# A change to a kernel

A Trainium2 kernel in Tile for eight cores. Each change is traced through the code before it is run; then its result is given, and at the end why.

## The inputs

From the reference program:

~~~python
kernel_name = 'mk_conv_seq_d2_conv_nchw512_367a32'
~~~

The reference program's inputs, by name, type and shape, before any split over the cores:

~~~text
x: bfloat16 [8, 512, 32, 32]
L0_conv_gn1_scale: bfloat16 [512]
L0_conv_gn1_bias: bfloat16 [512]
L0_conv_w_qkv: bfloat16 [1536, 512]
L0_conv_b_qkv: bfloat16 [1536]
L0_conv_w_proj: bfloat16 [512, 512]
L0_conv_b_proj: bfloat16 [512]
L0_conv_gn2_scale: bfloat16 [512]
L0_conv_gn2_bias: bfloat16 [512]
L1_conv_v_qkv: bfloat16 [1536, 512]
L1_conv_g_qkv: bfloat16 [1536]
L1_conv_v_out: bfloat16 [512, 512]
L1_conv_g_out: bfloat16 [512]
~~~

## The kernel

This version passes the check below.

~~~python
import ml_dtypes
import numpy as np
from concourse import mybir
from concourse.libnrt import (
    PhysicalAddress,
    get_dma_mask_from_physical,
    logical_to_physical_core_id,
)
import concourse.bass as bass
BF = mybir.dt.bfloat16
F32 = mybir.dt.float32
I32 = mybir.dt.int32
ACTF = mybir.ActivationFunctionType
ALU = mybir.AluOpType
AX = mybir.AxisListType
ENG = mybir.EngineType
GROUPS8 = [list(range(8))]
RT2 = 2.0 ** -0.5
ALL = ("core_a", "core_b", "hbm")
QB = 2
ZLO, ZHI = 1e-30, 1e30
def input_shard_spec():
    return {
        "x": (ALL, None, None, None),
        "L0_conv_w_proj": (ALL, None),
        "L1_conv_v_out": (ALL, None),
        "L1_conv_g_out": (ALL,),
    }
def kernel(tc, ins, outs):
    nc = tc.nc
    te, ve, se, ge, sy = nc.tensor, nc.vector, nc.scalar, nc.gpsimd, nc.sync
    out = outs[0]
    se.preload_act_table_set("natural_log_exp_and_others")
    ident_d = nc.inline_tensor(np.eye(128, dtype=ml_dtypes.bfloat16), "ident_c")
    bd = np.kron(np.eye(8), np.full((16, 16), 1.0 / 16.0)).astype(np.float32)
    bd_d = nc.inline_tensor(bd, "bdiag_c")
    from contextlib import ExitStack
    st = ExitStack()
    cp = st.enter_context(tc.sbuf_pool(name="persist", bufs=1))
    ps = st.enter_context(tc.psum_pool(name="psum", bufs=1))
    def ps_s(shape=(128, 2, 512), dt=F32, name="pss"):
        return ps.tile(list(shape), dt, name=name, tag="S", bufs=3)
    def ps_mm(shape=(128, 512), dt=F32, name="psmm"):
        return ps.tile(list(shape), dt, name=name, tag="mm", bufs=2)
    xb = cp.tile([128, 4, 1024], BF, name="xb")
    xv = ins["x"][:, :, :, :].rearrange("b (m p) h w -> p (b m) (h w)", p=128)
    wn = cp.tile([128, 4, 3, 512], BF, name="wn", tag="P", bufs=4)
    wv = ins["L0_conv_w_qkv"][:, :].rearrange(
        "(p two s j) c -> two p j s c", two=2, s=3, j=64
    )
    prow = cp.tile([20, 128], BF, name="prow")
    prow2 = cp.tile([25, 128], BF, name="prow2")
    ge.memset(prow2[:], 0.0)
    def rows(eng, t, name, off, n):
        eng.dma_start(out=t[off : off + n, :], in_=ins[name][:].rearrange("(m p) -> m p", p=128))
    def load_wn(eng, p):
        for two in range(2):
            eng.dma_start(out=wn[two * 64 : two * 64 + 64, p], in_=wv[two, p])
    ident = cp.tile([128, 128], BF, name="ident")
    sy.dma_start(out=xb[:, 0], in_=xv[:, 0])
    se.dma_start(out=ident[:], in_=ident_d[:, :])
    sy.dma_start(out=xb[:, 1], in_=xv[:, 1])
    rows(se, prow, "L0_conv_gn1_scale", 0, 4)
    sy.dma_start(out=xb[:, 2], in_=xv[:, 2])
    rows(se, prow, "L0_conv_gn1_bias", 4, 4)
    sy.dma_start(out=xb[:, 3], in_=xv[:, 3])
    bqv = ins["L0_conv_b_qkv"][:].rearrange("(p two s j) -> two p s j", two=2, s=3, j=64)
    for two in range(2):
        se.dma_start(out=prow[8:20, two * 64 : two * 64 + 64], in_=bqv[two])
    bdiag = cp.tile([128, 128], F32, name="bdiag")
    ge.dma_start(out=bdiag[:], in_=bd_d[:, :])
    load_wn(sy, 0)
    rows(ge, prow2, "L0_conv_b_proj", 0, 4)
    rows(ge, prow2, "L0_conv_gn2_scale", 4, 4)
    rows(ge, prow2, "L0_conv_gn2_bias", 8, 4)
    rows(ge, prow2, "L1_conv_g_qkv", 12, 12)
    ge.dma_start(out=prow2[24:25, 0:64], in_=ins["L1_conv_g_out"][:].rearrange("(a p) -> a p", a=1))
    for p in range(1, 4):
        load_wn(sy, p)
    vq = cp.tile([128, 12, 512], BF, name="vq", tag="vq")
    vqd = ins["L1_conv_v_qkv"][:, :].rearrange("(t p) c -> p t c", p=128)
    for q in range(3):
        sy.dma_start(out=vq[:, 4 * q : 4 * q + 4], in_=vqd[:, 4 * q : 4 * q + 4])
    vo = cp.tile([64, 512], BF, name="vo")
    sy.dma_start(out=vo[:], in_=ins["L1_conv_v_out"][:, :])
    wp = cp.tile([64, 512], BF, name="wp")
    sy.dma_start(out=wp[:], in_=ins["L0_conv_w_proj"][:, :])
    vsl = cp.tile([128, 12, 64], BF, name="vsl")
    pid = sy.partition_id()
    with nc.allow_non_contiguous_dma("column share"):
        sy.dma_start(out=vsl[:], in_=vqd[:, :, bass.ds(pid * 64, 64)])
    eps = cp.tile([128, 1], F32, name="eps")
    ge.memset(eps[:], 1e-5)
    tiny = cp.tile([128, 1], F32, name="tiny")
    ge.memset(tiny[:], 1e-30)
    ones = cp.tile([128, 128], BF, name="ones")
    ge.memset(ones[:], 1.0)
    man = [tc.manual_schedule(engines={ENG.PE})]
    man[0].__enter__()
    def remanual(*engs):
        man[0].__exit__(None, None, None)
        man[0] = tc.manual_schedule(engines=set(engs))
        man[0].__enter__()
    wT = cp.tile([128, 2, 4, 4, 128], BF, name="wT", tag="wT")
    wvT = cp.tile([128, 4, 512], BF, name="wvT", tag="wvT")
    def tr_qk(p):
        pt = ps_mm((128, 2, 4, 128), BF, "ptw")
        for s in (1, 0):
            for k in range(4):
                te.transpose(pt[:, s, k], wn[:, p, s, k * 128 : k * 128 + 128], ident[:])
        (se.copy if p == 3 else ve.tensor_copy)(wT[:, 0:2, p], pt[:])
    def tr_v23():
        pt = ps_mm((128, 2, 4, 128), BF, "ptw")
        for i in range(2):
            for k in range(4):
                te.transpose(pt[:, i, k], wn[:, 2 + i, 2, k * 128 : k * 128 + 128], ident[:])
        for i in range(2):
            ve.tensor_copy(wvT[:, :, (2 + i) * 128 : (3 + i) * 128], pt[:, i])
    wz = cp.tile([128, 512], BF, name="wz")
    ve.memset(wz[:], 0.0)
    def warm(n):
        pw = ps_mm(name="pwarm")
        for _ in range(n):
            te.matmul(pw[:], wz[:, 0:128], wz[:], start=True, stop=True)
    warm(12)
    def tr_pre(p):
        pt = ps_s((128, 4, 4, 128), BF, "ptpre")
        for s in (1, 0, 2):
            for k in range(4):
                te.transpose(pt[:, s, k], wn[:, p, s, k * 128 : k * 128 + 128], ident[:])
        se.copy(wT[:, 0:2, p], pt[:, 0:2])
        return lambda: ve.tensor_copy(wvT[:, :, p * 128 : p * 128 + 128], pt[:, 2])
    prm = cp.tile([128, 20], F32, name="prm")
    ptp = ps_mm((128, 20), BF, "ptprm")
    te.transpose(ptp[:], prow[:], ident[0:20, 0:20])
    wv_evac = [tr_pre(0)]
    prm2 = cp.tile([128, 25], F32, name="prm2")
    def tr_prm2():
        ptp = ps_mm((128, 25), BF, "ptprm")
        te.transpose(ptp[:], prow2[:], ident[0:25, 0:25])
        ve.tensor_copy(prm2[:], ptp[:])
    def add_beta2():
        for m in range(4):
            ge.tensor_scalar(xb[:, m], xb[:, m], prm2[:, 8 + m : 9 + m], None, op0=ALU.add)
    def bq(p, s):
        return prm[:, 8 + 3 * p + s : 9 + 3 * p + s]
    def gn_sums(pg, s_, q_=None):
        te.matmul(
            pg[:].rearrange("p m s -> p (m s)"), bdiag[:], s_[:].rearrange("p m s -> p (m s)"),
            start=True, stop=(q_ is None),
        )
        if q_ is not None:
            te.matmul(pg[:, :, 1], bdiag[:], q_[:], start=False, stop=True)
    def gn_affine(pg, n, gamma, beta, tag, shift=None):
        mu = cp.tile([128, 4], F32, name="mu" + tag)
        rs = cp.tile([128, 4], F32, name="rs" + tag)
        m2 = cp.tile([128, 4], F32, name="m2" + tag)
        a = cp.tile([128, 4], F32, name="ga" + tag)
        b = cp.tile([128, 4], F32, name="gb" + tag)
        mg = cp.tile([128, 4], F32, name="mg" + tag)
        with tc.high_priority():
            ve.tensor_scalar(mu[:], pg[:, :, 0], 1.0 / n, None, op0=ALU.mult)
            ve.tensor_mul(m2[:], pg[:, :, 0], mu[:])
            ve.tensor_sub(rs[:], pg[:, :, 1], m2[:])
            se.activation(rs[:], rs[:], ACTF.Ln, bias=eps[:], scale=1.0 / n)
            se.activation(rs[:], rs[:], ACTF.Exp, scale=-0.5)
            if shift is not None:
                ve.tensor_sub(mu[:], mu[:], shift)
            ve.scalar_tensor_tensor(mg[:], mu[:], -1.0, gamma, op0=ALU.mult, op1=ALU.mult)
            if beta is not None:
                ve.tensor_mul(b[:], mg[:], rs[:])
                ve.tensor_mul(a[:], rs[:], gamma)
                ve.tensor_add(b[:], b[:], beta)
            else:
                ve.tensor_mul(a[:], rs[:], gamma)
                ve.tensor_mul(b[:], mg[:], rs[:])
        return a, b, mu
    st2 = cp.tile([128, 4, 2], F32, name="st2a")
    sq2 = cp.tile([128, 4], F32, name="sq2a")
    ge.memset(sq2[:], 0.0)
    bst = cp.tile([128, 4, 2, 6], F32, name="bsta")
    junk = cp.tile([128, 1024], BF, name="junk", tag="aT")
    se.activation(junk[:], xb[:, 1], ACTF.Copy, scale=1.0 / 1024, accum_out=st2[:, 1, 0:1])
    se.activation(junk[:], xb[:, 1], ACTF.Square, scale=1.0 / 32, accum_out=st2[:, 1, 1:2])
    for m in (0, 2, 3):
        for h in range(2):
            ve.bn_stats(bst[:, m, h], xb[:, m, h * 512 : h * 512 + 512])
        ve.bn_aggr(st2[:, m], bst[:, m].rearrange("p a b -> p (a b)"))
        ve.tensor_mul(sq2[:, m : m + 1], st2[:, m, 0:1], st2[:, m, 0:1])
    ve.tensor_copy(prm[:], ptp[:])
    pg1 = ps_mm((128, 4, 2), F32, "pg")
    gn_sums(pg1, st2, sq2)
    a1, b1, _ = gn_affine(pg1, 1, prm[:, 0:4], prm[:, 4:8], "1")
    warm(3)
    wv_evac.append(tr_pre(1))
    hn = cp.tile([128, 4, 1024], BF, name="hn", tag="hn")
    for h in range(2):
        for m in (3, 0, 1, 2):
            hs = slice(h * 512, h * 512 + 512)
            if m == 3:
                se.activation(hn[:, m, hs], xb[:, m, hs], ACTF.Identity, bias=b1[:, m : m + 1], scale=a1[:, m : m + 1])
            else:
                ve.tensor_scalar(
                    hn[:, m, hs], xb[:, m, hs], a1[:, m : m + 1], b1[:, m : m + 1], op0=ALU.mult, op1=ALU.add
                )
    qk = cp.tile([128, 2, 4, 1024], BF, name="qk", tag="qk")
    V = cp.tile([128, 8, 8, 65], BF, name="V")
    ge.memset(V[:, :, :, 64:65], 1.0)
    aT = cp.tile([128, 8, 512], BF, name="aT", tag="aT")
    ac = cp.tile([128, 4, 1024], BF, name="ac", tag="ac")
    zall = cp.tile([128, 2, 8, 4], F32, name="zall")
    def proj_qk(s, p, h, act=False):
        pm = ps_mm()
        for k in (0, 1, 2, 3):
            te.matmul(
                pm[:], wT[:, s, p, k], hn[:, k, h * 512 : h * 512 + 512],
                start=(k == 0), stop=(k == 3),
            )
        dst = qk[:, s, p, h * 512 : h * 512 + 512]
        if act:
            se.activation(dst, pm[:], ACTF.Identity, bias=bq(p, s))
        else:
            ve.tensor_scalar(dst, pm[:], bq(p, s), None, op0=ALU.add)
    def proj_v(stile):
        pm = ps_mm()
        for k in range(4):
            te.matmul(
                pm[:], hn[:, k, stile * 128 : stile * 128 + 128], wvT[:, k],
                start=(k == 0), stop=(k == 3),
            )
        ve.tensor_copy(V[:, stile, :, 0:64], pm[:].rearrange("p (h j) -> p h j", j=64))
    Pt = {}
    def unit(half, p, s8):
        if s8 == 0:
            Pt[half, p] = cp.tile([128, 8, 2, 512], BF, name="P", tag="P", bufs=4)
        P = Pt[half, p]
        hs = slice(half * 512, half * 512 + 512)
        S = ps_s()
        for hd in range(2):
            pr = slice(hd * 64, hd * 64 + 64)
            te.matmul(
                S[:, hd], qk[pr, 1, p, s8 * 128 : s8 * 128 + 128], qk[pr, 0, p, hs],
                start=True, stop=True,
            )
        se.activation(P[:, s8], S[:], ACTF.Exp, scale=0.125)
    def attn_v(half, p, hd):
        P = Pt[half, p]
        h = 2 * p + hd
        av = ps_mm((128, 4, 65), name="av")
        for tt in range(4):
            for s8 in range(8):
                te.matmul(
                    av[:, tt], P[:, s8, hd, tt * 128 : tt * 128 + 128], V[:, s8, h],
                    start=(s8 == 0), stop=(s8 == 7),
                )
        ve.reciprocal(zall[:, half, h], av[:, :, 64])
        ve.tensor_mul(
            aT[:, half * 4 : half * 4 + 4, h * 64 : h * 64 + 64],
            av[:, :, 0:64],
            zall[:, half, h].unsqueeze(2).broadcast_to([128, 4, 64]),
        )
    def a_tr(half, p):
        pt = ps_mm((128, 4, 128), BF, "pta")
        for i in range(4):
            te.transpose(pt[:, i], aT[:, half * 4 + i, p * 128 : p * 128 + 128], ident[:])
        ve.tensor_scalar(
            ac[:, p, half * 512 : half * 512 + 512], pt[:].rearrange("p a b -> p (a b)"),
            bq(p, 2), None, op0=ALU.add,
        )
    every = cp.tile([128, 4, 4, 512], BF, name="every")
    def wcol(kind, k, m):
        return every[:, kind, k, m * 128 : m * 128 + 128]
    o1 = cp.tile([128, 4, 512], BF, name="o1")
    bst2 = cp.tile([128, 4, 2, 6], F32, name="bstb")
    st20 = cp.tile([128, 4, 2], F32, name="st20")
    st2t = cp.tile([128, 4, 2], F32, name="st2t")
    mv4 = [cp.tile([128, 4, 2], F32, name=f"mv4{h}") for h in range(2)]
    def proj_mm(pm, half, m, ks):
        for k in ks:
            te.matmul(
                pm, wcol(3, k, m), ac[:, k, half * 512 : half * 512 + 512],
                start=(k == 0), stop=(k == 3),
            )
    def st_first():
        ve.tensor_add(st20[:, :, 0], mv4[0][:, :, 0], prm2[:, 0:4])
        ve.tensor_mul(st20[:, :, 1], st20[:, :, 0], st20[:, :, 0])
        ve.tensor_add(st20[:, :, 1], st20[:, :, 1], mv4[0][:, :, 1])
    def proj_h0(m):
        pm = ps_mm()
        proj_mm(pm[:], 0, m, range(4))
        ve.bn_stats(bst2[:, m, 0], pm[:])
        ve.tensor_copy(o1[:, m], pm[:])
        ve.bn_aggr(mv4[0][:, m], bst2[:, m, 0])
        if m == 3:
            st_first()
    jk = cp.tile([128, 512], BF, name="junk2")
    own = cp.tile([128, 4, 4, 64], BF, name="own", tag="own")
    rw = cp.tile([128, 13], F32, name="rw")
    rw2 = cp.tile([128, 12], F32, name="rw2")
    rqk = cp.tile([128, 4], F32, name="rqk")
    vsg = cp.tile([128, 12, 64], BF, name="vsg")
    vsa = cp.tile([128, 4, 64], BF, name="vsa")
    ss = cp.tile([128, 13], F32, name="ssw")
    ge.memset(ss[:], 1.0)
    sqw = cp.tile([128, 4, 512], F32, name="sqw", tag="ac")
    bstw = cp.tile([128, 4, 6], F32, name="bstw")
    mvw = cp.tile([128, 4, 2], F32, name="mvw")
    def fold_st(q):
        v, n, k = (vq[:, 4 * q : 4 * q + 4], 128, 4) if q < 3 else (vo[:].unsqueeze(1), 64, 1)
        t = sqw[0:n, 0:k]
        ge.tensor_tensor(t, v, v, op=ALU.mult)
        w = 256
        while w > 1:
            ge.tensor_tensor(t[:, :, 0:w], t[:, :, 0:w], t[:, :, w : 2 * w], op=ALU.add)
            w //= 2
        ge.tensor_tensor(ss[0:n, 4 * q : 4 * q + k].unsqueeze(2), t[:, :, 0:1], t[:, :, 1:2], op=ALU.add)
    def fold_sd(t):
        ve.bn_stats(bstw[:, t], vq[:, 8 + t])
        ve.bn_aggr(mvw[:, t], bstw[:, t])
    def fold_prep():
        ve.tensor_mul(ss[:, 8:12], mvw[:, :, 0], mvw[:, :, 0])
        ve.tensor_add(ss[:, 8:12], ss[:, 8:12], mvw[:, :, 1])
        ve.tensor_scalar(ss[:, 8:12], ss[:, 8:12], 512.0, None, op0=ALU.mult)
        se.activation(rw[:], ss[:], ACTF.Ln)
        se.activation(rw[:], rw[:], ACTF.Exp, scale=-0.5)
        ve.tensor_mul(rw[:], rw[:], prm2[:, 12:25])
        ve.tensor_scalar(vo[:], vo[:], rw[0:64, 12:13], None, op0=ALU.mult)
        ve.tensor_mul(rw2[:], rw[:, 0:12], rw[:, 0:12])
        ve.tensor_mul(rqk[:], rw[:, 0:4], rw[:, 4:8])
        ve.tensor_mul(vsa[:], vsl[:, 0:4], rqk[:].unsqueeze(2).broadcast_to([128, 4, 64]))
        ge.tensor_mul(vsg[:], vsl[:], rw2[:].unsqueeze(2).broadcast_to([128, 12, 64]))
    woT = cp.tile([128, 4, 64], BF, name="woT")
    def fold_tr():
        pt = ps_mm((128, 2, 4, 64), BF, "ptf")
        for k in range(4):
            te.transpose(pt[:, 0, k], vo[:, k * 128 : k * 128 + 128], ident[0:64, 0:64])
            te.transpose(pt[:, 1, k], wp[:, k * 128 : k * 128 + 128], ident[0:64, 0:64])
        ve.tensor_mul(woT[:], pt[:, 0], rw[:, 8:12].unsqueeze(2).broadcast_to([128, 4, 64]))
        ve.tensor_copy(own[:, 3], pt[:, 1])
    def fold_ab():
        pm = ps_mm((128, 2, 4, 64), name="pab")
        for k in range(4):
            ks = slice(k * 128, k * 128 + 128)
            for o in range(4):
                te.matmul(pm[:, 0, k], vq[:, 4 + o, ks], vsa[:, o], start=(o == 0), stop=(o == 3))
        for k in range(4):
            ks = slice(k * 128, k * 128 + 128)
            for o in range(4):
                te.matmul(pm[:, 1, k], vq[:, 8 + o, ks], woT[:, o], start=(o == 0), stop=(o == 3))
        ve.tensor_copy(own[:, 0:2], pm[:])
    def fold_g():
        pm = ps_mm((128, 4, 64), name="pgg")
        for k in range(4):
            ks = slice(k * 128, k * 128 + 128)
            for i, o in enumerate(range(12)):
                te.matmul(pm[:, k], vq[:, o, ks], vsg[:, o], start=(i == 0), stop=(i == 11))
        ve.tensor_copy(own[:, 2], pm[:])
    def fold_gather():
        with tc.collective(replica_groups=GROUPS8, shared_outs=[every[:]], sems=1) as cc:
            (recv,) = cc.sems
            for q in range(2):
                cc.remote_dma_broadcast_einops(
                    every[:, 2 * q : 2 * q + 2].rearrange("p a k (r j) -> p (a k) r j", r=8),
                    own[:, 2 * q : 2 * q + 2].rearrange("p a k j -> p (a k) j"),
                    remote_sem=recv, repeat="R p f j -> S p f R j",
                )
            cc.wait_inc(recv, 32, acquire=[every[:]])
        for k in range(3):
            ve.tensor_scalar(
                every[:, 2, k, 128 * k + 128 :], every[:, 2, k, 128 * k + 128 :], 2.0, None, op0=ALU.mult
            )
    F = {i: [] for i in range(8)}
    def add(i, cost, fn, *a):
        F[i].append((cost, lambda: fn(*a)))
    def qk_(i, s, p, h):
        add(i, 1.05, proj_qk, s, p, h)
    def v_(i, s8):
        add(i, 1.05, proj_v, s8)
    def st_(i, *ts):
        for t in ts:
            add(i, 0.0, fold_st, t)
    def av_(i, h, p, hd):
        add(i, 1.05, attn_v, h, p, hd)
    def at_(i, h, p):
        add(i, 0.27, a_tr, h, p)
    def pj_(i, m):
        add(i, 1.05, proj_h0, m)
    qk_(0, 1, 0, 1)
    qk_(0, 1, 1, 0)
    add(0, 0.54, tr_v23)
    qk_(0, 0, 1, 0)
    qk_(0, 1, 1, 1)
    add(0, 0.54, tr_qk, 2)
    v_(0, 0)
    v_(0, 1)
    add(0, 0.54, tr_qk, 3)
    v_(0, 2)
    add(0, 0.1, tr_prm2)
    qk_(1, 1, 2, 0)
    qk_(1, 0, 2, 0)
    st_(1, 0, 1, 3)
    qk_(1, 1, 2, 1)
    v_(1, 3)
    v_(1, 4)
    qk_(2, 1, 3, 0)
    for t in range(4):
        add(2, 0.0, fold_sd, t)
    qk_(2, 0, 3, 0)
    v_(2, 5)
    qk_(2, 1, 3, 1)
    v_(2, 6)
    v_(3, 7)
    add(3, 0.0, fold_prep)
    qk_(3, 0, 0, 1)
    av_(3, 0, 0, 0)
    add(3, 0.3, fold_tr)
    av_(3, 0, 0, 1)
    add(3, 1.2, fold_ab)
    add(3, 1.8, fold_g)
    at_(3, 0, 0)
    add(3, 0.0, fold_gather)
    add(3, 0.0, add_beta2)
    qk_(4, 0, 1, 1)
    av_(4, 0, 1, 0)
    av_(4, 0, 1, 1)
    qk_(4, 0, 2, 1)
    at_(4, 0, 1)
    av_(5, 0, 2, 0)
    av_(5, 0, 2, 1)
    qk_(5, 0, 3, 1)
    at_(5, 0, 2)
    av_(5, 0, 3, 0)
    av_(5, 0, 3, 1)
    av_(6, 1, 0, 0)
    at_(6, 0, 3)
    av_(6, 1, 0, 1)
    pj_(6, 0)
    av_(6, 1, 1, 0)
    at_(6, 1, 0)
    av_(6, 1, 1, 1)
    pj_(6, 1)
    av_(7, 1, 2, 0)
    at_(7, 1, 1)
    av_(7, 1, 2, 1)
    pj_(7, 2)
    at_(7, 1, 2)
    pj_(7, 3)
    remanual(ENG.PE, ENG.Activation, ENG.Pool)
    proj_qk(1, 0, 0)
    proj_qk(0, 0, 0, act=True)
    for fn in wv_evac:
        fn()
    blocks = [(h, p) for h in range(2) for p in range(4)]
    seq = [(i, s8) for i in range(8) for s8 in range(8)]
    flat = []
    for i in range(8):
        tot = sum(c for c, _ in F[i])
        cum = 0.0
        for c, fn in F[i]:
            cum += c
            flat.append((8 * i + 8 * cum / tot, i, fn, c))
    j = 0
    for b in range(0, 64, QB):
        bl = seq[b : b + QB]
        while j < len(flat) and flat[j][1] < bl[-1][0]:
            flat[j][2]()
            j += 1
        for i, s8 in bl:
            unit(*blocks[i], s8)
        got = 0.0
        while j < len(flat) and flat[j][0] <= b + QB + 0.5:
            flat[j][2]()
            got += flat[j][3]
            j += 1
            if 0.05 < flat[j - 1][3] < 0.6 and got > 1.0:
                break
    while j < len(flat):
        flat[j][2]()
        j += 1
    remanual(ENG.PE)
    pjt = []
    pj = []
    def pj_new():
        pjt.append(ps_s(name="pj"))
        pj.append(pjt[-1][:, 0])
    for m in range(2):
        pj_new()
        proj_mm(pj[m], 1, m, range(3))
    attn_v(1, 3, 0)
    attn_v(1, 3, 1)
    pj_new()
    proj_mm(pj[2], 1, 2, range(3))
    a_tr(1, 3)
    okh = cp.tile([128, 64], F32, name="okh")
    ve.tensor_scalar(okh[:], zall[:].rearrange("p a b c -> p (a b c)"), ZHI, None, op0=ALU.is_le)
    okl = cp.tile([128, 64], F32, name="okl")
    okn = cp.tile([128, 1], F32, name="okn")
    ve.scalar_tensor_tensor(
        okl[:], zall[:].rearrange("p a b c -> p (a b c)"), ZLO, okh[:], op0=ALU.is_ge, op1=ALU.mult,
        accum_out=okn[:],
    )
    okb = cp.tile([128, 1], BF, name="okb")
    ve.tensor_copy(okb[:], okn[:])
    pj.append(ps_mm(name="pj3")[:])
    proj_mm(pj[3], 1, 3, range(3))
    bad = cp.tile([1, 1], I32, name="bad")
    pok = ps_mm((1, 1), F32, "pok")
    te.matmul(pok[:], okb[:], ones[:, 0:1], start=True, stop=True)
    ve.tensor_scalar(bad[:], pok[:], 8191.5, None, op0=ALU.is_lt)
    for m in range(4):
        proj_mm(pj[m], 1, m, (3,))
    rbad = nc.values_load(bad[:], min_val=0, max_val=1,
                          skip_runtime_bounds_check_because="the flag comes from a comparison, so it is 0 or 1")
    warm(6)
    t1 = cp.tile([128, 4, 512], BF, name="t1", tag="wvT")
    s0 = cp.tile([128, 1], F32, name="s0")
    q0 = cp.tile([128, 1], F32, name="q0")
    se.activation(t1[:, 0], pj[0], ACTF.Copy, accum_out=s0[:])
    se.activation(jk[:], pj[0], ACTF.Square, scale=512.0 ** -0.5, accum_out=q0[:])
    for m in range(1, 4):
        ve.bn_stats(bst2[:, m, 1], pj[m])
        se.copy(t1[:, m], pj[m])
    ge.tensor_scalar(mv4[1][:, 0, 0:1], s0[:], 1.0 / 512, None, op0=ALU.mult)
    v01, mn1, sq1 = (cp.tile([128, 4], F32, name=n_) for n_ in ("v01", "mn1", "sq1"))
    m02 = cp.tile([128, 1], F32, name="m02")
    ge.tensor_mul(m02[:], mv4[1][:, 0, 0:1], mv4[1][:, 0, 0:1])
    ge.tensor_sub(mv4[1][:, 0, 1:2], q0[:], m02[:])
    for m in range(1, 4):
        ve.bn_aggr(mv4[1][:, m], bst2[:, m, 1])
    def st_last():
        ve.tensor_add(mn1[:], mv4[1][:, :, 0], prm2[:, 0:4])
        ve.tensor_add(v01[:], mv4[1][:, :, 1], st20[:, :, 1])
        ve.tensor_mul(sq1[:], mn1[:], mn1[:])
        ve.tensor_add(st2t[:, :, 0], mn1[:], st20[:, :, 0])
        ve.tensor_add(st2t[:, :, 1], sq1[:], v01[:])
        gn_sums(pg2, st2t)
    pg2 = ps_mm((128, 4, 2), F32, "pg")
    st_last()
    def redo_with_max():
        fb = cp.tile([128, 4, 2, 1024], BF, name="fb", tag="P", bufs=4)
        fm = cp.tile([128, 2], F32, name="fm")
        fz = cp.tile([128, 1], F32, name="fz")
        Sb = [pjt[0][:, 1], pjt[1][:, 1]]
        av = pjt[2][:, 1, 0:65]
        pt = pjt[2][:, 1].bitcast(BF).rearrange("p (a b) -> p a b", b=128)
        with tc.For_i(0, 2, 1) as half:
            with tc.For_i(0, 4, 1) as p:
                for hd in range(2):
                    pr = slice(hd * 64, hd * 64 + 64)
                    ve.tensor_copy(
                        fb[0:64, 3, hd, 0:512], qk[pr, 0, bass.ds(p, 1), bass.ds(half * 512, 512)]
                    )
                    ve.tensor_copy(fb[0:64, 2, hd], qk[pr, 1, bass.ds(p, 1), :])
                with tc.For_i(0, 2, 1) as hd:
                    with tc.For_i(0, 4, 1) as tt:
                        for c in range(2):
                            te.matmul(
                                Sb[c], fb[0:64, 3, bass.ds(hd, 1), bass.ds(tt * 128, 128)],
                                fb[0:64, 2, bass.ds(hd, 1), c * 512 : c * 512 + 512], start=True, stop=True,
                            )
                            ve.reduce_max(fm[:, c : c + 1], Sb[c], axis=AX.X)
                        ve.tensor_max(fm[:, 0:1], fm[:, 0:1], fm[:, 1:2])
                        ve.tensor_scalar(fm[:, 0:1], fm[:, 0:1], -0.125, None, op0=ALU.mult)
                        for c in range(2):
                            se.activation(
                                fb[:, 0, 0, c * 512 : c * 512 + 512], Sb[c], ACTF.Exp, scale=0.125, bias=fm[:, 0:1]
                            )
                        for s8 in range(8):
                            te.transpose(pt[:, s8], fb[:, 0, 0, s8 * 128 : s8 * 128 + 128], ident[:])
                        se.copy(fb[:, 1, 0], pt.rearrange("p a b -> p (a b)"))
                        for s8 in range(8):
                            te.matmul(
                                av, fb[:, 1, 0, s8 * 128 : s8 * 128 + 128],
                                V[:, s8, bass.ds(2 * p + hd, 1), :], start=(s8 == 0), stop=(s8 == 7),
                            )
                        ve.reciprocal(fz[:], av[:, 64:65])
                        ve.tensor_scalar(
                            aT[:, bass.ds(half * 4 + tt, 1), bass.ds(p * 128 + hd * 64, 64)], av[:, 0:64],
                            fz[:], None, op0=ALU.mult,
                        )
                for i in range(4):
                    te.transpose(pt[:, i], aT[:, bass.ds(half * 4 + i, 1), bass.ds(p * 128, 128)], ident[:])
                ve.tensor_scalar(
                    ac[:, bass.ds(p, 1), bass.ds(half * 512, 512)], pt[:, 0:4].rearrange("p a b -> p (a b)"),
                    prm[:, bass.ds(3 * p + 10, 1)], None, op0=ALU.add,
                )
        for half in range(2):
            with tc.For_i(0, 4, 1) as m:
                for k in range(4):
                    te.matmul(
                        Sb[0], every[:, 3, k, bass.ds(m * 128, 128)],
                        ac[:, k, half * 512 : half * 512 + 512], start=(k == 0), stop=(k == 3),
                    )
                fst = cp.tile([128, 6], F32, name=f"fst{half}")
                ve.bn_stats(fst[:], Sb[0])
                ve.tensor_copy((o1 if half == 0 else t1)[:, bass.ds(m, 1)], Sb[0])
                ve.bn_aggr(mv4[half][:, bass.ds(m, 1)].rearrange("p a b -> p (a b)"), fst[:])
        st_first()
        st_last()
    with tc.If(rbad == 1, preferred_fallthrough_block=False):
        redo_with_max()
    a2, b2, mu2 = gn_affine(pg2, 2, prm2[:, 4:8], None, "2", shift=prm2[:, 0:4])
    warm(6)
    x1 = cp.tile([128, 4, 1024], BF, name="x1")
    def x1_ts(t, m):
        ve.tensor_scalar(
            t[:, m], t[:, m], mu2[:, m : m + 1], a2[:, m : m + 1], op0=ALU.subtract, op1=ALU.mult
        )
    def x1_act(t, m):
        se.activation(t[:, m], t[:, m], ACTF.Identity, bias=b2[:, m : m + 1], scale=a2[:, m : m + 1])
    with tc.high_priority():
        for m in range(4):
            if m % 2:
                x1_act(o1, m)
            else:
                x1_ts(o1, m)
            ve.tensor_add(x1[:, m, 0:512], o1[:, m], xb[:, m, 0:512])
        for m in range(4):
            x1_act(t1, m)
            ve.tensor_add(x1[:, m, 512:1024], t1[:, m], xb[:, m, 512:1024])
    xu = cp.tile([128, 4, 1024], BF, name="xu", tag="hn")
    xs = cp.tile([128, 2, 1024], BF, name="xs", tag="aT")
    rb = cp.tile([128, 1024], F32, name="rb")
    rp = cp.tile([128, 8], F32, name="rp")
    rps = cp.tile([128, 8], F32, name="rps")
    Vm = cp.tile([128, 8, 512], BF, name="Vm", tag="vq")
    wj = cp.tile([128, 4, 1024], BF, name="wj", tag="wT")
    e4 = cp.tile([128, 1], F32, name="e4")
    ge.memset(e4[:], 1e-4)
    def rms_chain(dst, src, n, tag):
        ln = cp.tile([128, n], F32, name="lnr" + tag, tag="lnr%d" % n, bufs=2)
        se.activation(ln[:], src, ACTF.Ln, scale=1.0 / 1536, bias=tiny[:])
        se.activation(ln[:], ln[:], ACTF.Exp, scale=0.5)
        if n > 8:
            se.activation(ln[:], ln[:], ACTF.Ln, bias=e4[:])
            se.activation(dst, ln[:], ACTF.Exp, scale=-1.0)
        else:
            ve.tensor_scalar(ln[:], ln[:], 1e-4, None, op0=ALU.add)
            ve.reciprocal(dst, ln[:])
    def g_mm(h, mp):
        hs = slice(h * 512, h * 512 + 512)
        pm = ps_s()
        for mm in range(2):
            m = 2 * mp + mm
            for k in range(m + 1):
                te.matmul(pm[:, mm], wcol(2, k, m), x1[:, k, hs], start=(k == 0), stop=(k == m))
        ve.tensor_mul(xu[:, 2 * mp : 2 * mp + 2, hs], pm[:], x1[:, 2 * mp : 2 * mp + 2, hs])
        if mp:
            ve.tensor_add(xs[:, :, hs], xu[:, 0:2, hs], xu[:, 2:4, hs])
    def ones_mm(h):
        hs = slice(h * 512, h * 512 + 512)
        prb = ps_mm()
        for m in range(2):
            te.matmul(prb[:], ones[:], xs[:, m, hs], start=(m == 0), stop=(m == 1))
        pr = ps_mm((128, 4), F32, "prp")
        for t in range(4):
            for m in range(2):
                te.matmul(
                    pr[:, t : t + 1], xs[:, m, h * 512 + t * 128 : h * 512 + t * 128 + 128], ones[:, 0:1],
                    start=(m == 0), stop=(m == 1),
                )
        rms_chain(rb[:, hs], prb[:], 512, f"b{h}")
        rms_chain(rp[:, 4 * h : 4 * h + 4], pr[:], 4, f"p{h}")
    def v_mm(j2):
        pm = ps_s()
        for jj in range(2):
            j = 2 * j2 + jj
            for k in range(4):
                te.matmul(
                    pm[:, jj], x1[:, k, j * 128 : j * 128 + 128], every[:, 1, k],
                    start=(k == 0), stop=(k == 3),
                )
        if j2 < 2:
            se.copy(Vm[:, 2 * j2 : 2 * j2 + 2], pm[:])
        else:
            for jj in range(2):
                se.activation(Vm[:, 2 * j2 + jj], pm[:, jj], ACTF.Copy, scale=rp[:, 2 * j2 + jj : 2 * j2 + jj + 1])
    def v_scale():
        for j in range(4):
            ge.tensor_scalar(Vm[:, j], Vm[:, j], rp[:, j : j + 1], None, op0=ALU.mult)
    def w_mm(h, cp2):
        hs = slice(h * 512, h * 512 + 512)
        pm = ps_s()
        for cc_ in range(2):
            c1 = 2 * cp2 + cc_
            for k in range(4):
                te.matmul(pm[:, cc_], wcol(0, k, c1), x1[:, k, hs], start=(k == 0), stop=(k == 3))
        ve.tensor_mul(
            wj[:, 2 * cp2 : 2 * cp2 + 2, hs], pm[:], rb[:, hs].unsqueeze(1).broadcast_to([128, 2, 512])
        )
    g_mm(0, 0)
    g_mm(0, 1)
    v_mm(0)
    v_mm(1)
    g_mm(1, 0)
    ones_mm(0)
    v_scale()
    g_mm(1, 1)
    w_mm(0, 0)
    ones_mm(1)
    w_mm(0, 1)
    w_mm(1, 0)
    w_mm(1, 1)
    ve.tensor_scalar(rps[:], rp[:], 512.0 ** -0.5, None, op0=ALU.mult)
    nrps = cp.tile([128, 8], F32, name="nrps")
    ve.tensor_scalar(nrps[:], rp[:], -(512.0 ** -0.5), None, op0=ALU.mult)
    y = cp.tile([128, 4, 4, 256], BF, name="y", tag="qk")
    PTs = [[cp.tile([128, 4, 256], BF, name="PT", tag="PT", bufs=4) for _ in range(2)] for _ in range(4)]
    Pes = {}
    PeA = cp.tile([128, 4, 1024], BF, name="PeA", tag="ac")
    def s_mm(it):
        S = ps_s((128, 1024))
        for h in range(2):
            for k in range(4):
                te.matmul(
                    S[:, h * 512 : h * 512 + 512], x1[:, k, it * 128 : it * 128 + 128],
                    wj[:, k, h * 512 : h * 512 + 512], start=(k == 0), stop=(k == 3),
                )
        mx = cp.tile([128, 1], F32, name="mx", tag="mx", bufs=4)
        ve.reduce_max(mx[:], S[:], axis=AX.X)
        nm = cp.tile([128, 1], F32, name="nm", tag="nm", bufs=4)
        se.activation(nm[:], mx[:], ACTF.Copy, scale=nrps[:, it : it + 1])
        Pe = PeA[:, it % 4]
        zz = cp.tile([128, 1], F32, name="zz", tag="zz", bufs=4)
        se.activation(Pe, S[:], ACTF.Exp, bias=nm[:], scale=rps[:, it : it + 1], accum_out=zz[:])
        rz = cp.tile([128, 1], F32, name="rz1", tag="rz1", bufs=4)
        ve.reciprocal(rz[:], zz[:])
        ve.tensor_scalar(Pe, Pe, rz[:], RT2, op0=ALU.mult, op1=ALU.mult)
        Pes[it] = Pe
    def t_mm(it):
        Pe = Pes[it]
        col = (it % 2) * 128
        dst = [PTs[it // 2][q][:, :, col : col + 128] for q in range(2)]
        if it < 6:
            pt = ps_mm((128, 8, 128), BF, "ptp")
            pts = [pt[:, 0:4], pt[:, 4:8]]
        else:
            pts = [ps_s((128, 4, 128), BF, "ptp")[:] for _ in range(2)]
        for j in range(8):
            te.transpose(pts[j // 4][:, j % 4], Pe[:, j * 128 : j * 128 + 128], ident[:])
        se.copy(dst[0], pts[0])
        if it < 6:
            se.copy(dst[1], pts[1])
        else:
            ve.tensor_copy(dst[1], pts[1])
    def pv(c, m):
        pm = ps_mm((128, 256))
        for j in range(8):
            te.matmul(pm[:], Vm[:, j, m * 128 : m * 128 + 128], PTs[c][j // 4][:, j % 4], start=(j == 0), stop=(j == 7))
        ve.scalar_tensor_tensor(
            y[:, c, m], x1[:, m, c * 256 : c * 256 + 256], RT2, pm[:], op0=ALU.mult, op1=ALU.add
        )
    for step in (
        "S0 S1 V2 V3 T0 T1 S2 S3 00 01 02 03 T2 T3 S4 10 11 S5 12 13 T4 S6 T5 S7 20 21 22 T6 23 T7 30 31 32 33"
    ).split():
        if step[0] == "S":
            s_mm(int(step[1]))
        elif step[0] == "V":
            v_mm(int(step[1]))
        elif step[0] == "T":
            t_mm(int(step[1]))
        else:
            pv(int(step[0]), int(step[1]))
    stage = [cp.tile([128, 7, 4, 256], BF, name=f"stage{c}", tag="P", bufs=4) for c in range(4)]
    ov = out[:, :, :, :].rearrange("b (m p) h w -> p b m (h w)", p=128)
    pieces = [(c, m, m + 2) for c in range(2) for m in (0, 2)] + [(c, m, m + 1) for c in (2, 3) for m in range(4)]
    with tc.collective(replica_groups=GROUPS8, shared_outs=[s[:] for s in stage], sems=len(pieces)) as cc:
        for arm in tc.SwitchCoreId([ENG.Pool, ENG.SP], n=128):
            r = arm.logical % 8
            base = arm.logical - r
            def phys(k, base=base, arm=arm):
                return logical_to_physical_core_id(base + k, arm.node_id_4, trn_type="TRN2")
            dphys = phys(0)
            pa = PhysicalAddress.from_phys(dphys, node_id=arm.node_id_4)
            if r == 0:
                cc.wait_entry_barrier(synchronizes=[s[:] for s in stage])
            for i, (c, m0, m1) in enumerate(pieces):
                cs = slice(c * 256, c * 256 + 256)
                if r:
                    cc.remote_dma(
                        stage[c][:, r - 1, m0:m1], y[:, c, m0:m1], remote_sem=cc.sems[i], pid=pa.pnc,
                        routing_id=pa.rid,
                        dma_engine_mask=get_dma_mask_from_physical(arm.pa.phys, dphys),
                    )
                else:
                    tot = sum(bin(get_dma_mask_from_physical(phys(s), dphys)).count("1") for s in range(1, 8))
                    sy.dma_start(out=ov[:, 0, m0:m1, cs], in_=y[:, c, m0:m1])
                    cc.wait_inc(cc.sems[i], tot, acquire=[stage[c][:, :, m0:m1]])
                    for a, b in [(m0, m1)] if m1 - m0 != 2 else [(m0, m0 + 1), (m0 + 1, m1)]:
                        sy.dma_start(out=ov[:, 1:8, a:b, cs], in_=stage[c][:, :, a:b])
    man[0].__exit__(None, None, None)
    st.close()
~~~

## The check

Each version is built for the chip and then run in the instruction-level simulator with its race detector on. The run must end, and the outputs must be finite and agree with the reference within bounds. A version can fail by a data race, a semaphore race, a deadlock, NaN or inf, wrong values, a read of memory that it has not written, or a refusal by the build. The simulator fills memory that was never written with NaN and refuses most reads of bytes that still belong to an earlier tile. Tile gives a tile its slot at its first write; tiles of one tag take their slots in the order in which the code first writes them, while other ready work may be reordered; a deadlock over slots is found when the kernel is built. The race detector takes semaphore waits and drains, with what follows from them, as order. Queue order serves between TensorE's matmuls and transposes, except in the row-tile case below; on another engine it does not order a compute instruction's write after an earlier compute instruction's read, whatever the distance. It also counts as data races, when nothing orders them, two engines on one PSUM bank and 32-partition quadrant, reads included; two matmuls from different row tiles of one tiling mode into one bank and quadrant; and two Pool instructions in which different Q7 cores both read or both write the same 16 partitions, the cores being counted from each operand's start partition. A wait on an engine's compute instruction covers its earlier compute instructions. Most reads of SBUF or PSUM bytes last written under another tensor's name are refused, padding included.

## Change 1, to the kernel above

~~~diff
--- before.py
+++ after.py
@@ -75,8 +75,13 @@
     rows(ge, prow2, "L0_conv_gn2_bias", 8, 4)
     rows(ge, prow2, "L1_conv_g_qkv", 12, 12)
     ge.dma_start(out=prow2[24:25, 0:64], in_=ins["L1_conv_g_out"][:].rearrange("(a p) -> a p", a=1))
-    for p in range(1, 4):
-        load_wn(sy, p)
+    load_wn(sy, 1)
+    wall = cp.tile([128, 4, 8, 3, 64], BF, name="wall", tag="wT")
+    for p in (2, 3):
+        sy.dma_start_transpose(
+            out=wall[:, p].rearrange("c (k t) s j -> c k (t s j)", t=2),
+            in_=ins["L0_conv_w_qkv"][p * 384 : p * 384 + 384, :],
+        )
     vq = cp.tile([128, 12, 512], BF, name="vq", tag="vq")
     vqd = ins["L1_conv_v_qkv"][:, :].rearrange("(t p) c -> p t c", p=128)
     for q in range(3):
@@ -101,21 +106,6 @@
         man[0].__exit__(None, None, None)
         man[0] = tc.manual_schedule(engines=set(engs))
         man[0].__enter__()
-    wT = cp.tile([128, 2, 4, 4, 128], BF, name="wT", tag="wT")
-    wvT = cp.tile([128, 4, 512], BF, name="wvT", tag="wvT")
-    def tr_qk(p):
-        pt = ps_mm((128, 2, 4, 128), BF, "ptw")
-        for s in (1, 0):
-            for k in range(4):
-                te.transpose(pt[:, s, k], wn[:, p, s, k * 128 : k * 128 + 128], ident[:])
-        (se.copy if p == 3 else ve.tensor_copy)(wT[:, 0:2, p], pt[:])
-    def tr_v23():
-        pt = ps_mm((128, 2, 4, 128), BF, "ptw")
-        for i in range(2):
-            for k in range(4):
-                te.transpose(pt[:, i, k], wn[:, 2 + i, 2, k * 128 : k * 128 + 128], ident[:])
-        for i in range(2):
-            ve.tensor_copy(wvT[:, :, (2 + i) * 128 : (3 + i) * 128], pt[:, i])
     wz = cp.tile([128, 512], BF, name="wz")
     ve.memset(wz[:], 0.0)
     def warm(n):
@@ -128,8 +118,10 @@
         for s in (1, 0, 2):
             for k in range(4):
                 te.transpose(pt[:, s, k], wn[:, p, s, k * 128 : k * 128 + 128], ident[:])
-        se.copy(wT[:, 0:2, p], pt[:, 0:2])
-        return lambda: ve.tensor_copy(wvT[:, :, p * 128 : p * 128 + 128], pt[:, 2])
+        wsp = wall[:, p].rearrange("c k s j -> c s k j")
+        ptv = pt[:].rearrange("c s k (t j) -> c s (k t) j", t=2)
+        se.copy(wsp[:, 0:2], ptv[:, 0:2])
+        return lambda: ve.tensor_copy(wsp[:, 2], ptv[:, 2])
     prm = cp.tile([128, 20], F32, name="prm")
     ptp = ps_mm((128, 20), BF, "ptprm")
     te.transpose(ptp[:], prow[:], ident[0:20, 0:20])
@@ -213,7 +205,7 @@
         pm = ps_mm()
         for k in (0, 1, 2, 3):
             te.matmul(
-                pm[:], wT[:, s, p, k], hn[:, k, h * 512 : h * 512 + 512],
+                pm[:], wall[:, p, 2 * k : 2 * k + 2, s, :], hn[:, k, h * 512 : h * 512 + 512],
                 start=(k == 0), stop=(k == 3),
             )
         dst = qk[:, s, p, h * 512 : h * 512 + 512]
@@ -225,7 +217,7 @@
         pm = ps_mm()
         for k in range(4):
             te.matmul(
-                pm[:], hn[:, k, stile * 128 : stile * 128 + 128], wvT[:, k],
+                pm[:], hn[:, k, stile * 128 : stile * 128 + 128], wall[:, :, 2 * k : 2 * k + 2, 2, :],
                 start=(k == 0), stop=(k == 3),
             )
         ve.tensor_copy(V[:, stile, :, 0:64], pm[:].rearrange("p (h j) -> p h j", j=64))
@@ -387,13 +379,10 @@
         add(i, 1.05, proj_h0, m)
     qk_(0, 1, 0, 1)
     qk_(0, 1, 1, 0)
-    add(0, 0.54, tr_v23)
     qk_(0, 0, 1, 0)
     qk_(0, 1, 1, 1)
-    add(0, 0.54, tr_qk, 2)
     v_(0, 0)
     v_(0, 1)
-    add(0, 0.54, tr_qk, 3)
     v_(0, 2)
     add(0, 0.1, tr_prm2)
     qk_(1, 1, 2, 0)
@@ -512,7 +501,7 @@
     rbad = nc.values_load(bad[:], min_val=0, max_val=1,
                           skip_runtime_bounds_check_because="the flag comes from a comparison, so it is 0 or 1")
     warm(6)
-    t1 = cp.tile([128, 4, 512], BF, name="t1", tag="wvT")
+    t1 = cp.tile([128, 4, 512], BF, name="t1")
     s0 = cp.tile([128, 1], F32, name="s0")
     q0 = cp.tile([128, 1], F32, name="q0")
     se.activation(t1[:, 0], pj[0], ACTF.Copy, accum_out=s0[:])
~~~

### Trace

1. Diff, hunk by hunk.
- Loads: `load_wn` only for p=0,1. New `wall` [128,4,8,3,64] BF, tag "wT"; two `sy.dma_start_transpose` fill `wall[:,2]` and `wall[:,3]`.
- `wT`, `wvT`, `tr_qk`, `tr_v23` removed.
- `tr_pre` evacuates its "S" PSUM tile into `wall[:,p]`, through rearranged views.
- `proj_qk`: stationary operand becomes `wall[:, p, 2*k:2*k+2, s, :]`.
- `proj_v`: moving operand becomes `wall[:, :, 2*k:2*k+2, 2, :]`.
- F[0] loses three entries, so its slot positions move.
- `t1` loses tag "wvT" and gets its own slot.

2. Layout of the transposes. `wv` splits rows as `(p two s j)`, so row = 384p + 192·two + 64s + j, 1536 rows in all. The DMA source is rows 384p..384p+383, shape [384,512]. `wall[:, p]` has strides 192 for (k t), 64 for s, 1 for j. In `"c (k t) s j -> c k (t s j)"` the t stride 192 equals 3·64, so the merge gives [128,4,384] with k stride 384. Read as out[c,k,r] = in[r,128k+c], r = 192t+64s+j lands at `wall[c,p,2k+t,s,j]`. That agrees with the row formula. The Trainium skill does not say how the builder orders a three-dimensional transpose output; 128 × 4 blocks is the order whose shape fits 512 columns.

3. Is the transpose legal? The skill's DMA page asks for HWDGE, an SBUF destination, 2-byte dtype, partition dim a multiple of 16 and 32-byte alignment. It is issued from `sy`; `L0_conv_w_qkv` already goes uncast from `sy` into BF `wn`, so it is bf16. 384, 512 and 128 are multiples of 16. Starts in the tile are p·3072 B, with block step 768 B, both multiples of 32. Both transposes are in one SP stream, so the two-stream corruption does not arise.

4. Could they meet remote writes? The debugging page warns of a hang when transposes overlap remote writes. `fold_gather` needs `own`, whose producers `fold_tr`, `fold_ab` and `fold_g` sit in F[3] on the manually ordered PE, after `proj_qk(1,2,0)` of F[1], which reads `wall[:,2]`, and after `proj_v(0)`, which reads every p. Hence a core's own sends follow its own transposes by data. Arrivals from a faster peer need a far-behind core, and Tile serializes transposes against remote-DMA sends. No cycle is visible.

5. `tr_pre`, p=0 then p=1. `pt` is [128,4,4,128] BF, 4096 B, two banks as earlier. `ptv` is [128,4,8,64]: index (s, 2k+t, j) holds transposed `wn` column t·64+j. `wsp` is [128,3,8,64] with strides s 64, k 192, j 1. `se.copy(wsp[:, 0:2], ptv[:, 0:2])` is 2×8×64 on both sides; the lambda copies 8×64. Each is partition plus at most three free dims, within the four-dimensional layout. s=3 of `pt` stays unwritten and unread. `wsp` and `ptv` are locals of each call, so the two lambdas hold p=0 and p=1 separately.

6. `proj_qk` operands. k=0, s=1, p=0: blocks 0:2, strides 192 and 1, 128 columns in order (t,j), the old column order two·64+j. k=3: blocks 6:8. Contraction rows are 128k+c, matching `hn[:, k]`. Is a split stationary pattern allowed? `redo_with_max` already gives `te.matmul` a three-dimensional `lhsT`, but with a unit dim. The hardware pattern is step/count pairs, so [2,64] fits.

7. `proj_v` operand: [128,4,2,64], strides 1536, 192, 1; 512 columns in order (p,t,j) = head 2p+t, then j. That is the order `V` unpacks with `(h j)`. Output `pm[:]` is flat [128,512]; the shape differs but the count is equal, and `Sb[c]` against `fb[0:64, 2, bass.ds(hd,1), ...]` already pairs unequal ranks. One bank.

8. Written before read? `wall[:,0:2]` s=0,1 by the ACT copies; s=2 by `for fn in wv_evac: fn()`, ahead of the first `proj_v`. `wall[:,2:4]` by the DMAs, in program order far earlier. `proj_qk(1,0,0)` precedes the s=2 evacuation and reads only s=1. Tile's tracked dependencies place the waits. `wn[:,2:4]` is never written, nor read.

9. F[0] positions. Total is 7·1.05+0.1 = 7.45. First item sits at 1.13, second at 2.26. At b=0 the limit is 2.5, so `proj_qk(1,0,1)` is issued after units s8=0,1 and before s8=4 reads that half of `qk`. Middle: b=4, limit 6.5, brings items up to `v_(0,1)` at 6.44. Then at b=6 the remaining two, at 7.89 and 8. F[0] is exhausted before block 1's units, which need `qk[:, :, 1]`. `tr_prm2` precedes every `prm2` read, in `fold_prep` and later.

10. Slots. "mm" loses three tiles, each previously consumed at once; ring order stays consistent. "S" is unchanged: two `tr_pre` tiles are evacuated before the units take a third turn. "wT": `wj` takes the slot once `wall`'s readers end, the last being `proj_qk(0,3,1)` in F[5]; `w_mm` comes later. Tag "P": `wn` is released earlier. No slot cycle.

11. Space, per partition. Limit 224−16 KiB, about 208 KiB. Large tags: xb 8192, P 4×16384=65536, vq 12288, wT now 12288, t1 4096, aT 8192, hn 8192, qk 16384, V 8320, ac 8192, every 16384, o1 4096, x1 8192, rb 4096, lnr512 4096, PT 8192: 196736. Medium: prow, prow2, ident, ones 1024, bdiag 512, vo and wp 2048, vsl 1536, wz 1024, zall 256, jk 1024, own 2048, vsg 1536, vsa 512, woT 512, okh and okl 512: 12544, giving 209280. Small tiles rounded to 32 B: about 2720 (gn 384, the four bufs=4 scalars 512, bst and bst2 384, the rest about 1440). Total about 212000 B, about 800 B below the limit. The change adds 4096 B: "wT" 8192→12288 while `t1` keeps 4096. It fits by this sum; any builder reserve is unseen.

12. `t1` in its own slot: `se.activation(t1[:, 0], ...)` and `se.copy(t1[:, m], ...)` write all four m before `x1_act` reads. No stale name.

13. Weighing: indices, order and values close. The riskiest new access is the transposed `wall[:, 2:4]` read by `proj_v`, closed by the `"c (k t) s j -> c k (t s j)"` row order; the next risk is the space margin, a build refusal if a reserve exceeds it. The forecast is a pass.

Verdict before the run: it passes the check (chance of passing: 71 in 100).

### Result

The version was refused by the build.

~~~text
AssertionError: matmul: the stationary operand (lhsT) lowers to [[6144, 128], [192, 2], [1, 64]], which must be a [K, M] pattern with exactly one free dimension (got 3 dims including the partition dim); slice or rearrange lhsT so its free dims merge (the compiler back end: "RHS AP can only have one free dimension")
~~~

## Trying a fix

The message refuses a `matmul` whose `lhsT` has more than one free dimension. Its [6144, 128] is `wall`'s row of 4·8·3·64 = 6144 elements over 128 partitions; [192, 2] is the two (k t) blocks, 3·64 apart; [1, 64] is j. That is `wall[:, p, 2 * k : 2 * k + 2, s, :]`, which the change put in `proj_qk` in place of the contiguous `wT[:, s, p, k]`. The step 192 differs from the run length 64, so the two do not merge. Step 6 took [2, 64] to fit. The repair must give each load one run. One 64-column matmul per block, writing its own 64 output partitions, does so and leaves the transposing DMAs and `wall` alone. A layout with t beside j would need the DMA outputs cut up. In `proj_v` the stationary `hn` slice is already one run; `wall` is the moving operand there.

~~~diff
--- before.py
+++ after.py
@@ -204,9 +204,11 @@
     def proj_qk(s, p, h, act=False):
         pm = ps_mm()
-        for k in (0, 1, 2, 3):
-            te.matmul(
-                pm[:], wall[:, p, 2 * k : 2 * k + 2, s, :], hn[:, k, h * 512 : h * 512 + 512],
-                start=(k == 0), stop=(k == 3),
-            )
+        for t in range(2):
+            for k in (0, 1, 2, 3):
+                te.matmul(
+                    pm[t * 64 : t * 64 + 64, :], wall[:, p, 2 * k + t, s, :],
+                    hn[:, k, h * 512 : h * 512 + 512],
+                    start=(k == 0), stop=(k == 3),
+                )
         dst = qk[:, s, p, h * 512 : h * 512 + 512]
         if act:
~~~

Each stationary operand is now [[6144, 128], [1, 64]]. Output row t·64+j is unchanged. Both halves contract over all 128 rows, so no second row tile appears; `start` clears only the quadrants its half writes, so the groups stay apart in one bank. No space is added. Still open behind the first fault are the three free dimensions of `proj_v`'s moving operand, the block order of the transposing DMA, and the narrow SBUF margin. Chance of passing: 66 in 100.

The patched version passed the check.

The run confirms the cause: with one 64-wide block of `wall` per load, the build accepts `proj_qk` and the whole check passes. The patch cures the fault for the check; it was not run on a chip. The transposing DMAs and `wall` stay. Given up is the full-width load: each `proj_qk` now issues eight matmuls with 64 stationary columns in place of four with 128. `proj_v` needed no mending.

## Why change 1 failed

The deciding rule comes from the message: the stationary operand must be a [K, M] pattern with exactly one free dimension. The SBUF page of the Trainium skill describes operands in general as step/count pairs, and the message is narrower for this operand. Before the change, `wT` kept the 128 columns of each s, p and k side by side, so every slice `wT[:, s, p, k]` was a single run.

On a chip. The build refuses this version, so no program exists and nothing reaches a chip.

The trace in hindsight. Step 6 went wrong. It asked the right question, "Is a split stationary pattern allowed?", and closed it with "The hardware pattern is step/count pairs, so [2,64] fits". A general operand format was taken as permission for `lhsT`. The precedent cited, the `redo_with_max` matmul, has only a unit dim beside its run, as the step itself noted. Other stationary slices in the passing kernel, such as `wT[:, s, p, k]`, `wcol(3, k, m)` and `P[:, s8, hd, tt * 128 : tt * 128 + 128]`, each reduce to one free dimension, so they gave no support to a split in two runs. Step 13 then ranked the read by `proj_v` as the riskiest new access, while the refusal fell on the stationary operand of `proj_qk`, and its forecast of a pass was wrong.

Step 9 also miscounts. `v_(0, 1)` is the sixth item, at 8·6.3/7.45 = 6.77, not 6.44. The limit of 6.5 at b=4 excludes it, and three items remain for b=6. Its conclusion still holds.

The patched version bears out the conclusions of steps 2, 7 and 11 for the check: its values agree with the reference while `proj_qk` and `proj_v` read the transposed `wall[:, 2:4]`, the moving operand of `proj_v` is accepted with its three free dimensions, and the tiles fit in SBUF.

To carry over. When a change gives a matmul's stationary operand a new layout, lower the slice to step/count pairs and check that its free dims merge into one; a precedent with a unit dim does not cover a real second dim.
